# A change to a kernel

A Trainium2 kernel in raw Bass for eight cores. Each change is traced through the code before it is run; then its result is given, and at the end why.

## The inputs

From the reference program:

~~~python
kernel_name = 'mk_sandwich_d1_jaxref_1024_ee0b01'
def setup_inputs(seed: int = 0):
    np.random.seed(seed)
    _w = jnp.asarray
    def _L0_attn_setup():
        import jax, jax.numpy as jnp
        import numpy as np
        DIM = 1024
        def _circ_conv(x, key):
            D = x.shape[-1]
            return jnp.fft.irfft(jnp.fft.rfft(x, axis=-1) * jnp.fft.rfft(key), n=D, axis=-1)
        def _circ_corr(x, key):
            D = x.shape[-1]
            return jnp.fft.irfft(jnp.fft.rfft(x, axis=-1) * jnp.conj(jnp.fft.rfft(key)), n=D, axis=-1)
        key = jax.random.key(seed)
        k0, k1, k2 = jax.random.split(key, 3)
        B, T, D = (4, 2048, DIM)
        x = jax.random.normal(k0, (B, T, D), dtype=jnp.float32)
        bind_key = jax.random.normal(k1, (D,), dtype=jnp.float32) * 0.02
        unbind_key = jax.random.normal(k2, (D,), dtype=jnp.float32) * 0.02
        gate = jnp.ones((1,), dtype=jnp.float32)
        decay = jnp.asarray(0.9, dtype=jnp.float32)
        return {'x': x, 'bind_key': bind_key, 'unbind_key': unbind_key, 'gate': gate, 'decay': decay}
    _L0_attn_in = _L0_attn_setup()
    def _L0_ffn_setup():
        import jax, jax.numpy as jnp
        import numpy as np
        DIM = 1024
        HIDDEN = 3072
        SCALE = 1.0 / 127.0
        def _dequant(w_int, dtype):
            return w_int.astype(dtype) * jnp.asarray(SCALE, dtype)
        key = jax.random.key(seed)
        k_x, k_g, k_u, k_d = jax.random.split(key, 4)
        x = jax.random.normal(k_x, (4, 2048, DIM), dtype=jnp.float32)
        w_gate = jax.random.randint(k_g, (HIDDEN, DIM), -127, 128, dtype=jnp.int32)
        w_up = jax.random.randint(k_u, (HIDDEN, DIM), -127, 128, dtype=jnp.int32)
        w_down = jax.random.randint(k_d, (DIM, HIDDEN), -127, 128, dtype=jnp.int32)
        return {'x': x, 'w_gate': w_gate, 'w_up': w_up, 'w_down': w_down}
    _L0_ffn_in = _L0_ffn_setup()
    _d = {
        "L0_attn_x": _L0_attn_in["x"],
        "L0_attn_bind_key": _L0_attn_in["bind_key"],
        "L0_attn_unbind_key": _L0_attn_in["unbind_key"],
        "L0_attn_gate": _L0_attn_in["gate"],
        "L0_attn_decay": _L0_attn_in["decay"],
        "L0_ffn_w_gate": _L0_ffn_in["w_gate"],
        "L0_ffn_w_up": _L0_ffn_in["w_up"],
        "L0_ffn_w_down": _L0_ffn_in["w_down"],
    }
    _x0 = _d["L0_attn_x"]
    _d["L0_attn_x"] = jax.random.normal(jax.random.fold_in(jax.random.key(seed), 1), (8, 2048, 1024), dtype=_x0.dtype)
    del _x0
    return _d
~~~

## The kernel

This version passes the check below. Lines that stand in the diff are not repeated here, as marked.

~~~python
import numpy as np
from contextlib import ExitStack
import concourse.bass as bass
import concourse.mybir as mybir
from concourse.bass_utils import run_bass_kernel_spmd
F32 = mybir.dt.float32
F16 = mybir.dt.float16
BF16 = mybir.dt.bfloat16
I32 = mybir.dt.int32
AF = mybir.ActivationFunctionType
ALU = mybir.AluOpType
TN = 16
ND = 8
NH = 24
NSLOT = 3
EPS = 1e-5
INV_D = 1.0 / 1024.0
INV127 = 1.0 / 127.0
class Prog:
    def __init__(self, nc, es):
        self.nc, self.es = nc, es
        self.q = {k: [] for k in ("tensor", "vector", "scalar", "gpsimd", "sync")}
        self.sem, self.val, self.seen = {}, {}, {}
        for k in ("tensor", "vector", "scalar", "gpsimd"):
            self.new_sem(k)
    def new_sem(self, name):
        self.sem[name] = self.es.enter_context(self.nc.semaphore("s_" + name))
        self.val[name] = 0
    def wait(self, eng, *toks):
        for tok in toks:
            if tok is None:
                continue
            if isinstance(tok, list):
                self.wait(eng, *tok)
                continue
            name, v = tok
            if self.seen.get((eng, name), 0) >= v:
                continue
            self.seen[(eng, name)] = v
            self.q[eng].append(lambda e, s=self.sem[name], v=v: e.wait_ge(s, v))
    def put(self, eng, fn, *toks, sig=True):
        self.wait(eng, *toks)
        if not sig:
            self.q[eng].append(fn)
            return None
        self.val[eng] += 1
        self.q[eng].append(lambda e, f=fn, s=self.sem[eng]: f(e).then_inc(s, 1))
        return (eng, self.val[eng])
    def dma(self, eng, out, in_, name, *toks):
        if name not in self.sem:
            self.new_sem(name)
        self.wait(eng, *toks)
        self.val[name] += 16
        self.q[eng].append(lambda e, o=out, i=in_, s=self.sem[name]: e.dma_start(out=o, in_=i).then_inc(s, 16))
        return (name, self.val[name])
# ... lines 56 to 64 stand in the diff
    wdt = nc.dram_tensor("wdt", [128, NH * 1024], I32, kind="ExternalInput")
    out = nc.dram_tensor("out", [TN, 128, 1024], F32, kind="ExternalOutput")
    es = ExitStack()
    P = Prog(nc, es)
    top = [16512]
    def at(name, cols, dt, nbytes, off=None):
        if off is None:
            off = top[0]
            top[0] += (nbytes + 31) // 32 * 32
        return nc.alloc_sbuf_tensor_at(name, [128, cols], dt, offset=off), off
    X = [at(f"x{t}", 1024, F32, 4096)[0] for t in range(TN)]
    X2T, _ = at("x2t", 8192, BF16, 16384)
    H, HOFF = [], []
    for e in range(NH):
        h, o = at(f"h{e}", 1024, BF16, 2048)
        H.append(h)
        HOFF.append(o)
    WD, _ = at("wd", NH * 1024, BF16, NH * 2048)
    WGU, WOFF = [], []
    for i in range(NSLOT):
        wt, o = at(f"wgu{i}", 2048, BF16, 4096)
        WGU.append(wt)
        WOFF.append(o)
    V = [at(f"v{i}", 1024, F32, 4096)[0] for i in range(2)]
    X2S, _ = at("x2s", 1024, BF16, 2048)
    SIL = [at(f"sil{i}", 512, BF16, 1024)[0] for i in range(2)]
    G, _ = at("g", 1408, BF16, 2816)
    PW, _ = at("pw", 512, F32, 2048)
    L, _ = at("l", 512, F16, 1024)
    IDN, _ = at("idn", 128, BF16, 256)
    STA, _ = at("sta", 12 * 8, F32, 48 * 8)
# ... lines 96 to 111 stand in the diff
    X2S1, _ = at("x2s1", 1024, BF16, 2048, HOFF[4])
    ps = lambda n, cols, dt: es.enter_context(nc.psum_tensor(n, [128, cols], dt))
# ... lines 114 to 148 stand in the diff
    sq = [None] * TN
    lna = [None] * TN
    x1 = [None] * TN
    c2 = [None] * TN
    sqx = [None] * TN
    ln2 = [None] * TN
# ... lines 155 to 202 stand in the diff
            off = (512 * fc - 128 * a) % 1024
# ... lines 204 to 210 stand in the diff
            retr[t], ln1[t], x1[t - 2] if t >= 2 else None)
# ... lines 212 to 240 stand in the diff
            lna[t], sq[t])
# ... lines 242 to 254 stand in the diff
        old = (x2t[t - 2] if t >= 2 else None) if t < 8 else (x2t[t - 1] if t > 8 else sqx[15])
        x2[t] = P.put("scalar", lambda e: e.activation(
            x2_buf(t)[:], X[t][:], AF.Identity, bias=NB3[:, t:t + 1], scale=R3[:, t:t + 1]), ln2[t], old)
    def x2t_mm(t):
        for d in range(ND):
            x2t[t] = P.put("tensor", lambda e, d=d: e.transpose(
                PT[:, 128 * d:128 * d + 128], x2_buf(t)[:, 128 * d:128 * d + 128], IDN[:]),
                x2[t], ld_idn, free["pt"], sig=(d == ND - 1))
    def evt_op(t, eng, *toks):
        dst = X2T[:].rearrange("p (d t) -> p d t", d=ND)[:, :, 128 * (t % 8):128 * (t % 8) + 128]
        src = PT[:].rearrange("p (d t) -> p d t", d=ND)
        if eng == "scalar":
            evt[t] = P.put("scalar", lambda e: e.activation(dst, src, AF.Identity, bias=0.0, scale=1.0), x2t[t], *toks)
        else:
            evt[t] = P.put("vector", lambda e: e.tensor_copy(dst, src), x2t[t], *toks)
        free["pt"] = evt[t]
    wload = [None] * NH
# ... lines 272 to 279 stand in the diff
    SR = [(PA, 0, "pa0"), (PA, 1, "pa1"), (PS, 0, "ps")]
    def sbank(i):
# ... lines 282 to 359 stand in the diff
                yield e, c
# ... lines 361 to 416 stand in the diff
    def down(hf, tl):
        t = 8 * hf + tl
        pair, keys = dnp[tl % 3]
        c = tl // 4
        ends = []
        for fc in range(2):
            for e in range(NH):
                tok = P.put("tensor", lambda e_, fc=fc, e=e: e_.matmul(
                    pair[:, 512 * fc:512 * fc + 512], H[e][:, 128 * tl:128 * tl + 128],
                    WD[:, 1024 * e + 512 * fc:1024 * e + 512 * fc + 512], start=(e == 0), stop=(e == NH - 1)),
                    ht[(hf, e, c)], wd_tok[e // 4], [free[k] for k in keys], sig=(e == NH - 1))
            ends.append(tok)
            if hf == 0 and fc == 0:
                x2t_mm(8 + tl)
                evt_op(8 + tl, "scalar", dn_start)
        dn_end[(hf, tl)] = ends[1]
        P.put("vector", lambda e: e.bn_stats(STA[:, 12 * (t % 8):12 * (t % 8) + 6], pair[:, 0:512]), ends[0], sig=False)
# ... lines 434 to 462 stand in the diff
        down(1, tl)
    P.wait("sync", store)
    with nc.Block() as block:
        @block.sync
        def _(e):
            for f in P.q["sync"]:
                f(e)
        @block.gpsimd
        def _(e):
            for f in P.q["gpsimd"]:
                f(e)
        @block.vector
        def _(e):
            for f in P.q["vector"]:
                f(e)
        @block.scalar
        def _(e):
            for f in P.q["scalar"]:
                f(e)
        @block.tensor
        def _(e):
            for f in P.q["tensor"]:
                f(e)
    es.close()
    return nc
def kernel(L0_attn_x, L0_attn_bind_key, L0_attn_unbind_key, L0_attn_gate, L0_attn_decay,
           L0_ffn_w_gate, L0_ffn_w_up, L0_ffn_w_down):
    x = np.ascontiguousarray(np.asarray(L0_attn_x), dtype=np.float32)
    b = np.asarray(L0_attn_bind_key)
    u = np.asarray(L0_attn_unbind_key)
    gate = np.asarray(L0_attn_gate).reshape(1)
    decay = np.asarray(L0_attn_decay).reshape(())
    wg = np.asarray(L0_ffn_w_gate)
# ... lines 496 to 506 stand in the diff
    wgt = wg.reshape(NH, 128, ND, 128).transpose(0, 3, 2, 1).reshape(NH, 128, 1024)
    wut = wu.reshape(NH, 128, ND, 128).transpose(0, 3, 2, 1).reshape(NH, 128, 1024)
    wgu_h = np.ascontiguousarray(np.concatenate([wgt, wut], axis=2))
    wdt = np.ascontiguousarray(wd.T.reshape(NH, 128, 1024).transpose(1, 0, 2).reshape(128, NH * 1024))
    nc = build_nc()
# ... lines 512 to 518 stand in the diff
    return np.stack([res.results[c]["out"].reshape(2048, 1024) for c in range(8)], axis=0)
~~~

## The check

Each version is built for the chip and then run in the instruction-level simulator with its race detector on. The run must end, and the outputs must be finite and agree with the reference within bounds. A version can fail by a data race, a semaphore race, a deadlock, NaN or inf, wrong values, a read of memory that it has not written, or a refusal by the build. The simulator fills memory that was never written with NaN and refuses most reads of bytes that still belong to an earlier tile.

## Change 1, to the kernel above

~~~diff
--- before.py
+++ after.py
@@ -56,9 +56,9 @@
 def build_nc():
     nc = bass.Bass("TRN2", target_bir_lowering=False)
     xin = nc.dram_tensor("xin", [TN, 128, 1024], F32, kind="ExternalInput")
-    hbi = nc.dram_tensor("hbi", [128, 1920], F32, kind="ExternalInput")
-    hui = nc.dram_tensor("hui", [128, 1024], F32, kind="ExternalInput")
-    csti = nc.dram_tensor("csti", [128, 1536], F16, kind="ExternalInput")
+    hki = nc.dram_tensor("hki", [128, 789], F32, kind="ExternalInput")
+    csti = nc.dram_tensor("csti", [128, 640], F16, kind="ExternalInput")
+    cspi = nc.dram_tensor("cspi", [128, 512], F16, kind="ExternalInput")
     idni = nc.dram_tensor("idni", [128, 128], BF16, kind="ExternalInput")
     scai = nc.dram_tensor("scai", [128, 2], F32, kind="ExternalInput")
     wgu = nc.dram_tensor("wgu", [NH, 128, 2048], I32, kind="ExternalInput")
@@ -96,16 +96,17 @@
     MV, _ = at("mv", 2 * TN, F32, 8 * TN)
     col = lambda n, w=TN: at(n, w, F32, 4 * w)[0]
     SCA, SIG, LND, S8 = col("sca", 2), col("sig", 1), col("lnd", 1), col("s8", 8)
-    NHF, Z = col("nhf", 1), col("z", 1)
-    R1, NMX, NB1 = col("r1"), col("nmx"), col("nb1")
-    SV, SQV, R2, C2 = col("sv"), col("sqv"), col("r2"), col("c2")
+    Z, NHF = col("z", 1), col("nhf", 1)
+    R1, NB1, NB1S, NMXS = col("r1"), col("nb1"), col("nb1s"), col("nmxs")
+    SV, SQV, R2, NC2 = col("sv"), col("sqv"), col("r2"), col("nc2")
     SX, SQX, R3, NB3 = col("sx"), col("sqx"), col("r3"), col("nb3")
-    TA, TB, TC = col("ta"), col("tb"), col("tc")
+    MA, TA, MB, TB, GF = col("ma"), col("ta"), col("mb"), col("tb"), col("gf")
     assert top[0] <= 229368, top[0]
     LF, _ = at("lf", 512, F32, 2048, HOFF[0])
-    CST, _ = at("cst", 1536, F16, 3072, HOFF[1])
-    HB, _ = at("hb", 1920, BF16, 3840, WOFF[1])
-    HU, _ = at("hu", 1024, BF16, 2048, WOFF[2])
+    CST, _ = at("cst", 640, F16, 1280, HOFF[1])
+    CSP, _ = at("csp", 512, F16, 1024, HOFF[2])
+    HK, _ = at("hk", 789, BF16, 1578, HOFF[3])
+    WARM, _ = at("warm", 512, BF16, 1024, HOFF[5])
     XH = [[at(f"xh{c}_{i}", 1024, F16, 2048, HOFF[b + i])[0] for i in range(4)] for c, b in enumerate((20, 12, 20, 20))]
     ZT = [at(f"zt{c}", 4096, BF16, 8192, HOFF[b])[0] for c, b in enumerate((16, 8, 16, 16))]
     JNK = [at(f"jnk{i}", 1024, BF16, 2048, HOFF[6 + i])[0] for i in range(2)]
@@ -114,35 +115,44 @@
     PA, PB, PC = ps("pa", 1024, F32), ps("pb", 1024, F32), ps("pc", 1024, F32)
     PS = ps("psc", 512, F32)
     PT = ps("pt", 1024, BF16)
+    ld_hk = P.dma("gpsimd", HK[:], hki[:, :], "hk")
+    ld_sca = P.dma("scalar", SCA[:], scai[:, :], "sca")
     ld_cst = P.dma("scalar", CST[:], csti[:, :], "cst")
-    ld_sca = P.dma("scalar", SCA[:], scai[:, :], "sca")
     ld_idn = P.dma("scalar", IDN[:], idni[:, :], "idn")
-    ld_hu = P.dma("gpsimd", HU[:], hui[:, :], "hu")
-    ld_hb = P.dma("gpsimd", HB[:], hbi[:, :], "hb")
-    ld_x = [P.dma("sync", X[t][:], xin[t, :, :], f"x{t}") for t in range(TN)]
+    ld_csp = P.dma("scalar", CSP[:], cspi[:, :], "csp")
+    ld_x = []
+    for t in range(TN):
+        ld_x.append(P.dma("sync", X[t][:], xin[t, :, :], f"x{t}", ld_x[t - 3] if t >= 3 else None))
+    ms_w = P.put("vector", lambda e: e.memset(WARM[:], 0.0))
     ms_nh = P.put("gpsimd", lambda e: e.memset(NHF[:], -0.5))
     ms_z = P.put("vector", lambda e: e.memset(Z[:], 0.0))
+    free = {n: None for n in ("pa0", "pa1", "pb0", "pb1", "pc", "ps", "pt")}
+    def warm(n):
+        for i in range(n):
+            free["pb0"] = P.put("tensor", lambda e: e.matmul(
+                PB[:, 0:512], WARM[:, 0:128], WARM[:], start=True, stop=True), ms_w, sig=(i == n - 1))
     t = P.put("scalar", lambda e: e.activation(SIG[:], SCA[:, 0:1], AF.Sigmoid, bias=Z[:], scale=1.0), ld_sca, ms_z)
     t = P.put("vector", lambda e: e.tensor_scalar(SIG[:], SIG[:], 1e-18, None, ALU.max), t)
     t = P.put("scalar", lambda e: e.activation(LND[:], SIG[:], AF.Ln, bias=Z[:], scale=1.0), t)
-    t = P.put("scalar", lambda e: e.activation(LF[:], CST[:, 0:512], AF.Exp, bias=Z[:], scale=LND[:]), t, ld_cst)
-    tk_pw = P.put("scalar", lambda e: e.activation(PW[:], CST[:, 512:1024], AF.Exp, bias=Z[:], scale=LND[:]))
-    tk_l = P.put("vector", lambda e: e.tensor_tensor(L[:], LF[:], CST[:, 1024:1536], ALU.mult), t)
-    t = None
+    tk_lf = P.put("scalar", lambda e: e.activation(LF[:], CST[:, 0:512], AF.Exp, bias=Z[:], scale=LND[:]), t, ld_cst)
+    warm(10)
     for fc in range(2):
         for a in range(ND):
-            t = P.put("tensor", lambda e, fc=fc, a=a: e.matmul(
-                PC[:, 512 * fc:512 * fc + 512], HU[:, 128 * a:128 * a + 128],
-                HB[:, 128 * a + 512 * fc:128 * a + 512 * fc + 512], start=(a == 0), stop=(a == ND - 1)),
-                ld_hu, ld_hb, sig=(a == ND - 1))
-    pe_g = t
+            pe_g = P.put("tensor", lambda e, fc=fc, a=a: e.matmul(
+                PC[:, 512 * fc:512 * fc + 512], HK[:, 135 * fc + a:135 * fc + a + 128],
+                HK[:, 270 + a:270 + a + 512], start=(a == 0), stop=(a == ND - 1)),
+                ld_hk, sig=(a == ND - 1))
+    warm(10)
     P.put("scalar", lambda e: e.activation(G[:, 0:1024], PC[:], AF.Identity, bias=0.0, scale=SCA[:, 1:2]), pe_g)
     tk_g = P.put("scalar", lambda e: e.activation(G[:, 1024:1408], PC[:, 0:384], AF.Identity, bias=0.0, scale=SCA[:, 1:2]))
+    free["pc"] = tk_g
     st = [None] * TN
     ln1 = [None] * TN
+    ln1s = [None] * TN
     xh = [None] * TN
     scan = [[None] * ND for _ in range(4)]
     zt = [[None] * ND for _ in range(4)]
+    zt0 = None
     s8 = [None] * 4
     retr = [None] * TN
     vv = [None] * TN
@@ -155,48 +165,74 @@
     x2 = [None] * TN
     x2t = [None] * TN
     evt = [None] * TN
-    free = {n: None for n in ("pa0", "pa1", "pb0", "pb1", "pc", "ps", "pt")}
-    free["pc"] = tk_g
     def ln_stats(t):
         P.put("vector", lambda e: e.bn_stats(STA[:, 12 * (t % 8):12 * (t % 8) + 6], X[t][:, 0:512]), ld_x[t], sig=False)
         a = P.put("vector", lambda e: e.bn_stats(STA[:, 12 * (t % 8) + 6:12 * (t % 8) + 12], X[t][:, 512:1024]))
         st[t] = P.put("vector", lambda e: e.bn_aggr(MV[:, 2 * t:2 * t + 2], STA[:, 12 * (t % 8):12 * (t % 8) + 12]), a)
-    def power(dst, src, *toks):
-        return P.put("gpsimd", lambda e: e.tensor_tensor(dst, src, NHF[:], ALU.pow), *toks)
     def ts(dst, src, s1, s2, op0, op1, *toks):
         return P.put("gpsimd", lambda e: e.tensor_scalar(dst, src, s1, s2, op0, op1), *toks)
+    def rpow(dst, src, s1, op0, *toks):
+        a = ts(dst, src, s1, 1.0, op0, ALU.mult, *toks)
+        return P.put("gpsimd", lambda e: e.tensor_tensor(dst, dst, NHF[:], ALU.pow), ms_nh, a)
     def ln1_small(t):
         c = slice(t, t + 1)
-        a = ts(TA[:, c], MV[:, 2 * t + 1:2 * t + 2], EPS, 1.0, ALU.add, ALU.mult, st[t])
-        b = ts(NMX[:, c], MV[:, 2 * t:2 * t + 1], -1.0, 1.0, ALU.mult, ALU.mult)
-        a = power(R1[:, c], TA[:, c], a, ms_nh)
-        ln1[t] = ts(NB1[:, c], NMX[:, c], R1[:, c], 1.0, ALU.mult, ALU.mult, a, b)
-    def xhat(t):
+        a = rpow(R1[:, c], MV[:, 2 * t + 1:2 * t + 2], EPS, ALU.add, st[t])
+        ln1[t] = ts(NB1[:, c], MV[:, 2 * t:2 * t + 1], R1[:, c], -1.0, ALU.mult, ALU.mult, a)
+    def ln1_shift(t):
+        c = slice(t, t + 1)
+        ts(NMXS[:, c], MV[:, 2 * t:2 * t + 1], -1.0 / 32, 1.0, ALU.mult, ALU.mult)
+        ln1s[t] = ts(NB1S[:, c], NB1[:, c], 1.0 / 32, 1.0, ALU.mult, ALU.mult, ln1[t])
+    def xhat(t, eng="gpsimd"):
         ch, i = t // 4, t % 4
         old = scan[0][ND - 1] if ch == 2 else (scan[2][ND - 1] if ch == 3 else None)
-        xh[t] = P.put("gpsimd", lambda e: e.tensor_scalar(
-            XH[ch][i][:], X[t][:], R1[:, t:t + 1], NB1[:, t:t + 1], ALU.mult, ALU.add), ln1[t], old)
+        if eng == "scalar":
+            xh[t] = P.put("scalar", lambda e: e.activation(
+                XH[ch][i][:], X[t][:], AF.Identity, bias=NB1[:, t:t + 1], scale=R1[:, t:t + 1]), ln1[t], old)
+        else:
+            xh[t] = P.put("gpsimd", lambda e: e.tensor_scalar(
+                XH[ch][i][:], X[t][:], R1[:, t:t + 1], NB1[:, t:t + 1], ALU.mult, ALU.add), ln1[t], old)
     def scan_mm(ch, d, bank, key):
         for sg in range(4):
             scan[ch][d] = P.put("tensor", lambda e, sg=sg: e.matmul(
                 bank[:, 128 * sg:512], XH[ch][sg][:, 128 * d:128 * d + 128], L[:, 0:512 - 128 * sg],
                 start=(sg == 0), stop=(sg == 3), skip_group_check=True),
                 tk_l, xh[4 * ch + sg], free[key], sig=(sg == 3))
-    def scan_ev(ch, d, bank, key, eng="vector"):
+    def scan_ev(ch, d, bank, key):
         dst = ZT[ch][:, 512 * d:512 * d + 512]
         old = retr[3] if ch == 2 else (retr[11] if ch == 3 else None)
-        if ch == 0 and eng == "scalar":
-            zt[ch][d] = P.put("scalar", lambda e: e.activation(dst, bank[:], AF.Identity, bias=0.0, scale=1.0), scan[ch][d])
-        elif ch == 0:
-            zt[ch][d] = P.put("vector", lambda e: e.tensor_copy(dst, bank[:]), scan[ch][d])
-        else:
-            zt[ch][d] = P.put("vector", lambda e: e.scalar_tensor_tensor(
-                dst, PW[:], S8[:, d:d + 1], bank[:], ALU.mult, ALU.add), scan[ch][d], tk_pw, s8[ch - 1], old)
+        zt[ch][d] = P.put("vector", lambda e: e.scalar_tensor_tensor(
+            dst, PW[:], S8[:, d:d + 1], bank[:], ALU.mult, ALU.add), scan[ch][d], tk_pw, s8[ch - 1], old)
         free[key] = zt[ch][d]
         if d == ND - 1 and ch < 3:
-            s8[ch] = P.put("vector", lambda e: e.tensor_copy(
-                S8[:].rearrange("p (d o) -> p d o", o=1),
-                ZT[ch][:].rearrange("p (d t) -> p d t", d=ND)[:, :, 511:512]), zt[ch])
+            s8_op(ch, zt[ch])
+    def s8_op(ch, toks):
+        s8[ch] = P.put("vector", lambda e: e.tensor_copy(
+            S8[:].rearrange("p (d o) -> p d o", o=1),
+            ZT[ch][:].rearrange("p (d t) -> p d t", d=ND)[:, :, 511:512]), toks)
+    def scan_first():
+        for d in range(ND):
+            tok = P.put("tensor", lambda e, d=d: e.matmul(
+                PA[:, 128 * d:128 * d + 128], XH[0][0][:, 128 * d:128 * d + 128], L[:, 0:128],
+                start=True, stop=True), tk_l, xh[0], sig=(d == ND - 1))
+        z = P.put("scalar", lambda e: e.activation(
+            ZT[0][:].rearrange("p (d t) -> p d t", d=ND)[:, :, 0:128], PA[:].rearrange("p (d t) -> p d t", d=ND),
+            AF.Identity, bias=0.0, scale=1.0), tok)
+        free["pa0"] = free["pa1"] = z
+        return z
+    def scan_next(d, bank, key, eng):
+        for sg in range(4):
+            lo, off = (0, 128) if sg == 0 else (128 * sg - 128, 0)
+            tok = P.put("tensor", lambda e, sg=sg, lo=lo, off=off: e.matmul(
+                bank[:, lo:384], XH[0][sg][:, 128 * d:128 * d + 128], L[:, off:off + 384 - lo],
+                start=(sg == 0), stop=(sg == 3), skip_group_check=True),
+                tk_l, xh[sg], free[key], sig=(sg == 3))
+        scan[0][d] = tok
+        dst = ZT[0][:, 512 * d + 128:512 * d + 512]
+        if eng == "scalar":
+            zt[0][d] = P.put("scalar", lambda e: e.activation(dst, bank[:, 0:384], AF.Identity, bias=0.0, scale=1.0), tok)
+        else:
+            zt[0][d] = P.put("vector", lambda e: e.tensor_copy(dst, bank[:, 0:384]), tok)
+        free[key] = zt[0][d]
     def retr_mm(t, fc, pair, keys):
         ch, i = t // 4, t % 4
         for a in range(ND):
@@ -204,7 +240,7 @@
             retr[t] = P.put("tensor", lambda e, a=a, off=off: e.matmul(
                 pair[:, 512 * fc:512 * fc + 512], ZT[ch][:, 512 * a + 128 * i:512 * a + 128 * i + 128],
                 G[:, off:off + 512], start=(a == 0), stop=(a == ND - 1)),
-                zt[ch][a], tk_g, [free[k] for k in keys], sig=(a == ND - 1))
+                zt0 if t == 0 else zt[ch][a], tk_g, [free[k] for k in keys], sig=(a == ND - 1))
     def v_op(t, pair, keys):
         vv[t] = P.put("vector", lambda e: e.scalar_tensor_tensor(
             V[t % 2][:], X[t][:], R1[:, t:t + 1], pair[:], ALU.mult, ALU.add, accum_out=SV[:, t:t + 1]),
@@ -212,29 +248,21 @@
         for k in keys:
             free[k] = vv[t]
     jtok = [None, None, None]
+    jseq = []
     def junk(t):
         i = len(jseq) % 2 if t < 8 else 2
         jseq.append(i)
         return i, (JNK[i] if i < 2 else X2S)
-    jseq = []
     def sq_op(t):
         i, jnk = junk(t)
         jtok[i] = sq[t] = P.put("scalar", lambda e: e.activation(
-            jnk[:], V[t % 2][:], AF.Square, bias=NB1[:, t:t + 1], scale=1.0, accum_out=SQV[:, t:t + 1]),
-            vv[t], x2t[6] if t >= 8 else None, jtok[i])
-    def rstd_small(t, s, s2, shift, rdst, *toks):
+            jnk[:], V[t % 2][:], AF.Square, bias=NB1S[:, t:t + 1], scale=1.0 / 32, accum_out=SQV[:, t:t + 1]),
+            vv[t], ln1s[t], x2t[6] if t >= 8 else None, jtok[i])
+    def lna_small(t):
         c = slice(t, t + 1)
-        a = ts(TA[:, c], s[:, c], INV_D, shift[:, c], ALU.mult, ALU.add, *toks)
-        b = ts(TB[:, c], TA[:, c], TA[:, c], -1.0, ALU.mult, ALU.mult, a)
-        b = ts(TC[:, c], s2[:, c], INV_D, TB[:, c], ALU.mult, ALU.add, b)
-        b = ts(TC[:, c], TC[:, c], EPS, 1.0, ALU.add, ALU.mult, b)
-        return power(rdst[:, c], TC[:, c], b), a
-    def lna_small(t):
-        lna[t], _ = rstd_small(t, SV, SQV, NB1, R2, sq[t], vv[t])
-    def c2_small(t):
-        c = slice(t, t + 1)
-        a = ts(TB[:, c], SV[:, c], -INV_D, 1.0, ALU.mult, ALU.mult, lna[t])
-        c2[t] = ts(C2[:, c], TB[:, c], R2[:, c], 1.0, ALU.mult, ALU.mult, a)
+        a = ts(MA[:, c], SV[:, c], INV_D, NB1[:, c], ALU.mult, ALU.add, vv[t])
+        a = ts(TA[:, c], MA[:, c], MA[:, c], EPS, ALU.mult, ALU.subtract, a)
+        lna[t] = rpow(R2[:, c], SQV[:, c], TA[:, c], ALU.subtract, a, sq[t])
     def x1_op(t):
         x1[t] = P.put("vector", lambda e: e.scalar_tensor_tensor(
             X[t][:], V[t % 2][:], R2[:, t:t + 1], X[t][:], ALU.mult, ALU.add, accum_out=SX[:, t:t + 1]),
@@ -242,13 +270,14 @@
     def sqx_op(t):
         i, jnk = junk(t)
         jtok[i] = sqx[t] = P.put("scalar", lambda e: e.activation(
-            jnk[:], X[t][:], AF.Square, bias=NMX[:, t:t + 1], scale=1.0, accum_out=SQX[:, t:t + 1]), x1[t], jtok[i])
+            jnk[:], X[t][:], AF.Square, bias=NMXS[:, t:t + 1], scale=1.0 / 32, accum_out=SQX[:, t:t + 1]), x1[t], jtok[i])
     def ln2_small(t):
         c = slice(t, t + 1)
-        r, _ = rstd_small(t, SX, SQX, NMX, R3, sqx[t], c2[t])
-        r = ts(R3[:, c], R3[:, c], INV127, 1.0, ALU.mult, ALU.mult, r)
-        a = ts(TB[:, c], SX[:, c], -INV_D, 1.0, ALU.mult, ALU.mult)
-        ln2[t] = ts(NB3[:, c], TB[:, c], R3[:, c], 1.0, ALU.mult, ALU.mult, r, a)
+        c2[t] = ts(NC2[:, c], SV[:, c], INV_D, R2[:, c], ALU.mult, ALU.mult, lna[t])
+        a = ts(MB[:, c], SX[:, c], INV_D, MV[:, 2 * t:2 * t + 1], ALU.mult, ALU.subtract, x1[t])
+        a = ts(TB[:, c], MB[:, c], MB[:, c], EPS, ALU.mult, ALU.subtract, a)
+        a = rpow(R3[:, c], SQX[:, c], TB[:, c], ALU.subtract, a, sqx[t])
+        ln2[t] = ts(NB3[:, c], SX[:, c], -INV_D, R3[:, c], ALU.mult, ALU.mult, a)
     def x2_buf(t):
         return X2S1 if (t < 8 and t % 2 == 1) else X2S
     def x2_op(t):
@@ -272,8 +301,7 @@
     upend = {}
     def load_w(hf, e):
         i = (hf * NH + e) % NSLOT
-        old = upend.get(hf * NH + e - NSLOT, pe_g)
-        wload[e] = P.dma("gpsimd", WGU[i][:], wgu[e, :, :], f"wg{i}", old)
+        wload[e] = P.dma("gpsimd", WGU[i][:], wgu[e, :, :], f"wg{i}", upend.get(hf * NH + e - NSLOT))
     wd_tok = []
     def load_wd(i):
         wd_tok.append(P.dma("gpsimd", WD[:, 4096 * i:4096 * i + 4096], wdt[:, 4096 * i:4096 * i + 4096], f"wd{i}"))
@@ -282,78 +310,99 @@
         ten, h, key = SR[i % 3]
         return ten[:, 512 * h:512 * h + 512], key
     RP = [(PC, ["pc"]), (PB, ["pb0", "pb1"])]
+    ln_stats(0)
+    ln1_small(0)
+    xhat(0)
+    ln_stats(1)
+    tk_l = P.put("vector", lambda e: e.tensor_tensor(L[:, 0:128], LF[:, 0:128], CST[:, 512:640], ALU.mult), tk_lf)
+    tk_l = P.put("vector", lambda e: e.tensor_copy(L[:, 128:512], LF[:, 128:512]))
+    ln1_small(1)
+    xhat(1, "scalar")
+    scan_first_done = scan_first()
+    zt0 = scan_first_done
+    ln_stats(2)
+    ln1_small(2)
+    xhat(2)
+    ln_stats(3)
+    ln1_small(3)
+    xhat(3, "scalar")
+    tk_pw = P.put("scalar", lambda e: e.activation(PW[:], CSP[:], AF.Exp, bias=Z[:], scale=LND[:]), ld_csp)
+    for fc in range(2):
+        retr_mm(0, fc, *RP[0])
     for t in range(4):
+        ln1_shift(t)
+    ln_stats(4)
+    ln1_small(4)
+    xhat(4)
+    ln_stats(5)
+    ln1_small(5)
+    xhat(5)
+    v_op(0, *RP[0])
+    for d in range(ND):
+        b, key = sbank(d)
+        scan_next(d, b, key, "vector" if d % 2 else "scalar")
+        if d == 2:
+            sq_op(0)
+            lna_small(0)
+    s8_op(0, zt[0])
+    x1_op(0)
+    ln1_shift(4)
+    ln1_shift(5)
+    sqx_op(0)
+    ln2_small(0)
+    for t in (6, 7):
         ln_stats(t)
         ln1_small(t)
         xhat(t)
-    for d in range(ND):
-        b, k = sbank(d)
-        scan_mm(0, d, b, k)
-        scan_ev(0, d, b, k, "scalar" if d % 2 == 0 else "vector")
-    for t in (4, 5):
-        ln_stats(t)
-        ln1_small(t)
-        xhat(t)
-    def step(k):
-        if 1 <= k:
-            sqx_op(k - 1)
-            ln2_small(k - 1)
+        ln1_shift(t)
+    for k in range(1, 8):
+        for fc in range(2):
+            retr_mm(k, fc, *RP[k % 2])
+        if k >= 2:
+            x2t_mm(k - 2)
         v_op(k, *RP[k % 2])
         sq_op(k)
         lna_small(k)
-        if k >= 1:
-            x2_op(k - 1)
-    for k in range(8):
-        for fc in range(2):
-            retr_mm(k, fc, *RP[k % 2])
-        step(k)
+        x2_op(k - 1)
         if k >= 2:
-            x2t_mm(k - 2)
-            evt_op(k - 2, "scalar")
-        if k < 2:
-            ln_stats(6 + k)
-            ln1_small(6 + k)
-            xhat(6 + k)
-        x1_op(k)
-        c2_small(k)
-        if k == 2:
-            for d in range(ND):
-                b, key = sbank(ND + d)
+            evt_op(k - 2, "vector")
+        if k in (2, 3):
+            for d in range(4 * k - 8, 4 * k - 4):
+                b, key = sbank(d)
                 scan_mm(1, d, b, key)
                 scan_ev(1, d, b, key)
+        x1_op(k)
+        sqx_op(k)
+        ln2_small(k)
         if k == 3:
             for e in range(NSLOT):
                 load_w(0, e)
         if k >= 4:
             ln_stats(4 + k)
             ln1_small(4 + k)
+            ln1_shift(4 + k)
             xhat(4 + k)
     silt = [None, None]
     ht = {}
-    def slot(hf, n, e, c):
+    dn_end = {}
+    def products(hf, n, e, c, half):
         s = (hf * NH + e) % NSLOT
         ten, k0, k1 = ((PA, "pa0", "pa1"), (PB, "pb0", "pb1"))[(n + hf) % 2]
         ev = [evt[8 * hf + 4 * c + i] for i in range(4)]
-        for half, key in ((0, k0), (1, k1)):
-            for d in range(ND):
-                tok = P.put("tensor", lambda e_, d=d, half=half: e_.matmul(
-                    ten[:, 512 * half:512 * half + 512], WGU[s][:, 1024 * half + 128 * d:1024 * half + 128 * d + 128],
-                    X2T[:, 1024 * d + 512 * c:1024 * d + 512 * c + 512], start=(d == 0), stop=(d == ND - 1)),
-                    wload[e], ev, free[key], sig=(d == ND - 1))
-            if half == 0:
-                tg = tok
-        tu = tok
-        upend[hf * NH + e] = tu
-        sil = SIL[n % 2]
-        tsil = P.put("scalar", lambda e_: e_.activation(sil[:], ten[:, 0:512], AF.Silu, bias=Z[:], scale=1.0), tg, silt[n % 2])
-        free[k0] = tsil
-        th = P.put("vector", lambda e_: e_.scalar_tensor_tensor(
-            H[e][:, 512 * c:512 * c + 512], sil[:], INV127, ten[:, 512:1024], ALU.mult, ALU.mult),
-            tsil, tu, dn_end.get((hf - 1, 4 * c + 3)))
-        silt[n % 2] = th
-        free[k1] = th
-        ht[(hf, e, c)] = th
-    dn_end = {}
+        for d in range(ND):
+            tok = P.put("tensor", lambda e_, d=d: e_.matmul(
+                ten[:, 512 * half:512 * half + 512], WGU[s][:, 1024 * half + 128 * d:1024 * half + 128 * d + 128],
+                X2T[:, 1024 * d + 512 * c:1024 * d + 512 * c + 512], start=(d == 0), stop=(d == ND - 1)),
+                wload[e], ev, free[(k0, k1)[half]], sig=(d == ND - 1))
+        if half == 0:
+            silt[n % 2] = P.put("scalar", lambda e_: e_.activation(
+                SIL[n % 2][:], ten[:, 0:512], AF.Silu, bias=Z[:], scale=INV127), tok, silt[n % 2])
+            free[k0] = silt[n % 2]
+        else:
+            upend[hf * NH + e] = tok
+            ht[(hf, e, c)] = silt[n % 2] = free[k1] = P.put("vector", lambda e_: e_.scalar_tensor_tensor(
+                H[e][:, 512 * c:512 * c + 512], SIL[n % 2][:], INV127 * INV127, ten[:, 512:1024], ALU.mult, ALU.mult),
+                silt[n % 2], tok, dn_end.get((hf - 1, 4 * c + 3)))
     def order():
         for c in range(2):
             for e in range(NSLOT):
@@ -361,56 +410,47 @@
         for e in range(NSLOT, NH):
             for c in range(2):
                 yield e, c
-    items = {}
-    n = 3
+    work = {}
+    def put_at(n, half, fn):
+        work.setdefault((n, half), []).append(fn)
+    SB = [(PC[:, 0:512], "pc"), (PC[:, 512:1024], "pc1"), (PS[:], "ps")]
+    free["pc1"] = free["pc"]
+    def scan_item(ch, d):
+        b, key = SB[d % 3]
+        scan_mm(ch, d, b, key)
+        scan_ev(ch, d, b, key)
+    def retr_item(t, fc):
+        retr_mm(t, fc, PC, ["pc", "pc1"])
+        if fc == 1:
+            v_op(t, PC, ["pc", "pc1"])
+            sq_op(t)
+            lna_small(t)
+    put_at(0, 1, lambda: (x2t_mm(6), evt_op(6, "vector")))
+    put_at(2, 0, lambda: (x2t_mm(7), evt_op(7, "vector")))
+    n = 4
     for ch in (2, 3):
-        for d in range(0, ND, 2):
-            items[n] = [("s", ch, d), ("s", ch, d + 1)]
-            n += 1
+        for d in range(ND):
+            put_at(n + d // 2, d % 2, lambda ch=ch, d=d: scan_item(ch, d))
+        n += 4
         for t in range(4 * ch, 4 * ch + 4):
-            items[n] = [("r", t, 0)]
-            items[n + 1] = [("r", t, 1)]
+            put_at(n, 1, lambda t=t: retr_item(t, 0))
+            put_at(n + 1, 1, lambda t=t: retr_item(t, 1))
+            put_at(n + 2, 1, lambda t=t: x1_op(t))
+            put_at(n + 3, 0, lambda t=t: (sqx_op(t), ln2_small(t)))
             n += 2
-    later = {}
-    def at_slot(m, fn):
-        later.setdefault(m, []).append(fn)
     for t in range(12, 16):
-        m = 4 + 2 * (t - 12)
-        at_slot(m, lambda t=t: ln_stats(t))
-        at_slot(m, lambda t=t: ln1_small(t))
-        at_slot(max(m, 9), lambda t=t: xhat(t))
-    sqx_op(7)
-    ln2_small(7)
+        put_at(9 + 2 * (t - 12), 0, lambda t=t: (ln_stats(t), ln1_small(t), ln1_shift(t), xhat(t)))
     x2_op(7)
     for n, (e, c) in enumerate(order()):
-        slot(0, n, e, c)
-        if c == 1 and e + NSLOT < NH:
-            load_w(0, e + NSLOT)
-        if e in (3, 6, 9, 12, 15, 18) and c == 1:
-            load_wd(len(wd_tok))
-        for fn in later.pop(n, []):
-            fn()
-        if n == 0:
-            x2t_mm(6)
-            evt_op(6, "scalar")
-        if n == 2:
-            x2t_mm(7)
-            evt_op(7, "scalar")
-        for it in items.get(n, []):
-            if it[0] == "s":
-                _, ch, d = it
-                scan_mm(ch, d, PS[:], "ps")
-                scan_ev(ch, d, PS[:], "ps")
-            else:
-                _, t, fc = it
-                retr_mm(t, fc, PC, ["pc"])
-                if fc == 1:
-                    v_op(t, PC, ["pc"])
-                    sq_op(t)
-                    lna_small(t)
-                    at_slot(n + 1, lambda t=t: (x1_op(t), c2_small(t)))
-                    at_slot(n + 2, lambda t=t: (sqx_op(t), ln2_small(t)))
-    dnp = [(PC, ["pc"]), (PA, ["pa0", "pa1"]), (PB, ["pb0", "pb1"])]
+        for half in range(2):
+            products(0, n, e, c, half)
+            if half == 1 and c == 1 and e + NSLOT < NH:
+                load_w(0, e + NSLOT)
+            if half == 1 and e in (3, 6, 9, 12, 15, 18) and c == 1:
+                load_wd(len(wd_tok))
+            for fn in work.pop((n, half), []):
+                fn()
+    dnp = [(PC, ["pc", "pc1"]), (PA, ["pa0", "pa1"]), (PB, ["pb0", "pb1"])]
     fin = [None] * TN
     obuf = [None, None]
     store = []
@@ -434,29 +474,29 @@
         a = P.put("vector", lambda e: e.bn_stats(STA[:, 12 * (t % 8) + 6:12 * (t % 8) + 12], pair[:, 512:1024]), ends[1])
         a = P.put("vector", lambda e: e.bn_aggr(MV[:, 2 * t:2 * t + 2], STA[:, 12 * (t % 8):12 * (t % 8) + 12]), a)
         s = slice(t, t + 1)
-        b = ts(TA[:, s], MV[:, 2 * t + 1:2 * t + 2], EPS, 1.0, ALU.add, ALU.mult, a)
-        b = power(R1[:, s], TA[:, s], b)
-        g = ts(TB[:, s], MV[:, 2 * t:2 * t + 1], R1[:, s], -1.0, ALU.mult, ALU.mult, b)
-        g = ts(NB1[:, s], TB[:, s], C2[:, s], 1.0, ALU.add, ALU.mult, g, c2[t])
+        b = rpow(R1[:, s], MV[:, 2 * t + 1:2 * t + 2], EPS, ALU.add, a)
+        g = ts(GF[:, s], MV[:, 2 * t:2 * t + 1], R1[:, s], NC2[:, s], ALU.mult, ALU.add, b, c2[t])
         o = V[tl % 2]
-        y = P.put("scalar", lambda e: e.activation(o[:], pair[:], AF.Identity, bias=NB1[:, s], scale=R1[:, s]), g, obuf[tl % 2])
+        for lo, hi in (((0, 512), (512, 1024)) if t == TN - 1 else ((0, 1024),)):
+            y = P.put("scalar", lambda e, lo=lo, hi=hi: e.activation(
+                o[:, lo:hi], pair[:, lo:hi], AF.Identity, bias=0.0, scale=R1[:, s]), b, obuf[tl % 2])
+            fin[t] = P.put("vector", lambda e, lo=lo, hi=hi: e.scalar_tensor_tensor(
+                X[t][:, lo:hi], o[:, lo:hi], GF[:, s], X[t][:, lo:hi], ALU.subtract, ALU.add), y, g)
+            store.append(P.dma("sync", out[t, :, lo:hi], X[t][:, lo:hi], f"st{t}", fin[t]))
         for k in keys:
             free[k] = y
-        fin[t] = P.put("vector", lambda e: e.tensor_tensor(X[t][:], X[t][:], o[:], ALU.add), y)
         obuf[tl % 2] = fin[t]
-        store.append(P.dma("sync", out[t, :, :], X[t][:], f"st{t}", fin[t]))
     dn_start = upend[NH - 1]
     x2_op(8)
     for tl in range(8):
-        if tl < 7:
-            pass
         down(0, tl)
         if tl < 7:
             x2_op(9 + tl)
         if tl < NSLOT:
             load_w(1, tl)
     for n, (e, c) in enumerate(order()):
-        slot(1, n, e, c)
+        for half in range(2):
+            products(1, n, e, c, half)
         if c == 1 and e + NSLOT < NH:
             load_w(1, e + NSLOT)
     for tl in range(8):
@@ -496,11 +536,13 @@
     wu = np.asarray(L0_ffn_w_up)
     wd = np.asarray(L0_ffn_w_down)
     q = np.arange(128)[:, None]
-    hbi = np.ascontiguousarray(b[(q + np.arange(1920)[None, :]) % 1024])
-    hui = np.ascontiguousarray(u[(q + np.arange(1024)[None, :]) % 1024])
+    n = np.arange(135)[None, :]
+    hki = np.ascontiguousarray(np.concatenate(
+        [u[(8 * q + n) % 1024], u[(8 * q + n + 512) % 1024], b[(8 * q + np.arange(519)[None, :]) % 1024]], axis=1))
     jj = np.arange(512)[None, :]
     csti = np.ascontiguousarray(np.concatenate(
-        [np.maximum(jj - q, 0), np.broadcast_to(jj + 1, (128, 512)), jj >= q], axis=1).astype(np.float16))
+        [np.maximum(jj - q, 0), jj[:, :128] >= q], axis=1).astype(np.float16))
+    cspi = np.ascontiguousarray(np.broadcast_to(jj + 1, (128, 512)).astype(np.float16))
     idni = np.eye(128, dtype=np.float32).astype(mybir.dt.np(BF16))
     scai = np.ascontiguousarray(np.concatenate(
         [np.broadcast_to(decay, (128, 1)), np.broadcast_to(gate, (128, 1))], axis=1).astype(np.float32))
@@ -512,7 +554,7 @@
     in_maps = []
     for c in range(8):
         in_maps.append(dict(
-            xin=x[c].reshape(TN, 128, 1024), hbi=hbi, hui=hui, csti=csti, idni=idni, scai=scai,
+            xin=x[c].reshape(TN, 128, 1024), hki=hki, csti=csti, cspi=cspi, idni=idni, scai=scai,
             wgu=wgu_h, wdt=wdt,
         ))
     res = run_bass_kernel_spmd(nc, in_maps, core_ids=list(range(8)))
~~~

### Trace

1. The diff in order.
 - Inputs: `hki` 789 columns, `csti` 640, new `cspi` 512.
 - Columns: C2, NMX and TC go; NB1S, NMXS, NC2, MA, MB, GF come. HB/HU leave the WGU slots; CSP, HK, WARM alias HOFF[2], [3], [5].
 - Start-up: throttled `ld_x`, warm matmuls into PB, a new G product.
 - Statistics: `rpow`, `ln1_shift`, 1/32-scaled squares, `lna_small`, `ln2_small`.
 - Scan: `scan_first`, `scan_next`, `s8_op`; `xhat` gains a scalar form.
 - Weights: `load_w` drops `pe_g`.
 - Loops: a new prologue, `products` by halves, `work` by (n, half), key "pc1".
 - Tail: GF, and two pieces with two stores for t = 15.

2. Space is near the limit. 16512 + X 65536 + X2T 16384 + H 49152 + WD 49152 + WGU 12288 + V 8192 + X2S 2048 + SIL 2048 + G 2816 + PW 2048 + L 1024 + IDN 256 + STA 384 + MV 128 gives 227968. SCA, SIG, LND, S8, Z and NHF take 192, then 17 columns of 64 take 1088: 229248, under 229368.

3. Does the new G product match? Old: sum over k of u[k+m]·b[k+512fc+j]. New: k = 8q+a, with u[k+m+512fc]·b[k+j]. At fc=1 the difference of indices is j-m-512, equal to j-m+512 modulo 1024. The last read is 277+512 = 789, the exact width. The F32 to BF16 load is issued from gpsimd, which the Trainium skill's DMA page requires for a cast.

4. Who writes the aliased bytes? HK is read by the PE before any product; H[3] is written after `tok` from the PE. CSP and CST are read by scalar (and CST by vector) long before H[1], H[2], whose writer waits on a later scalar value. WARM is memset under `ms_w`, and H[5] follows later PE tokens. JNK has its last write in `sqx_op(7)`, before H[6]. X2S1's last reader, `x2t_mm(7)`, is at n=2, while H[4] starts at n=8. WGU has no alias left, so dropping `pe_g` loses nothing.

5. L: the first 128 columns use the mask; columns 128 to 511 always have j >= q, so a copy is equal. `tk_l` is the later vector token and covers both increments.

6. `scan_first` writes eight 128-column pieces over PA's two banks, each start and stop, nothing accumulated across pieces. Scalar copies to columns 0:128 of each ZT block. `scan_next`, sg=0: `L[:, 128:512]`, 384 wide; sg=1: lo 0, L 0:384; sg=3: lo 256, L 0:128. These are output columns 128 to 511. It waits `free["pa0"]`, set to the scalar copy. `retr_mm(0)` waits `zt0`; t=1 waits every `zt[0][a]`.

7. Can the prologue lock? Scalar runs LF, G, xhat(1), the PA copy, xhat(3), PW. PE runs warm, G, warm, scan_first, retr 0, scan_next. scan_first needs xh[0] from gpsimd and `tk_l` from vector, which needs only LF. scan_next needs xh[3], after the PA copy. `sq_op(0)` waits `vv[0]`, queued on vector before its scan copies. No cycle appears.

8. Formulas. SQV is the mean square of V+NB1; TA = MA² - EPS; SQV - TA is variance plus EPS. SQX likewise, with shift MV's mean. NMXS has no token in `sqx_op`, but scalar already waited `ln1s[t]`, a higher count of the same gpsimd semaphore. x2 loses 1/127; Silu gains `scale=INV127` and H takes INV127². In the tail o - (mu·r + NC2) + X equals the old expression.

9. Middle loop, k=2: PE retr 2, x2t 0; vector v 2, evt 0, scans 0 to 3, x1 2. x2(1) has no older reader; x2(2) at k=3 waits x2t[0]. Chunk 1 scans rotate over PA and PS, while retr uses PC and PB.

10. FFN work. "pc1" copies v_op(6)'s token. Chunk 2 scans occupy n=4..7, retr 8..11 take n=8..15, chunk 3 takes 16..19, retr 12..15 take 20..27, and sqx 15 is at n=29. `retr_item` waits both PC keys. xhat(12) at n=9 finds scan[2][7] from n=7; xhat(15) at n=15 precedes n=16. ZT3 waits retr[11] from n=15. H[16] starts at n=32, after retr 15. evt[6], evt[7] exist before n=3, and all `work` keys fall below 48.

11. Tail data. `y` waits `b`, which follows both bn_stats through bn_aggr, so scalar does not meet vector in the pair's banks. For t = 15 the pieces 0:512 and 512:1024 are disjoint in o and X. MV is overwritten only after ln2, x2, x2t and evt in chain. No data race shows.

12. Tail semaphores. `store.append(P.dma("sync", out[t, :, lo:hi], X[t][:, lo:hi], f"st{t}", fin[t]))` runs twice at t = 15. `dma` creates "st15" once; the tokens are ("st15", 16) and ("st15", 32). Does anything order the first completion before the second issue? The second waits only `fin[15]`, a vector count. Sync waits on no store before the end, so both may be in flight.

13. Then `P.wait("sync", store)` unpacks the list in order: seen is 0, so wait_ge(st15, 16) is queued, then wait_ge(st15, 32). The Trainium skill's DMA page says up to 16 engines finish independently, completion is not FIFO per issuing engine, and two in-flight DMAs on one semaphore can fill the count for each other. So the wait for 16 can be met by increments of either store. The wait for 32 makes the final state safe, yet the first wait stays ambiguous.

14. Is this shared with older reuse? "wg0" to "wg2" are reused, but each reload waits `upend`, a PE token whose matmul waited the prior load. Every other store has one DMA per name. Only st15 has two unordered increments.

15. The arithmetic, aliases and banks close; the riskiest of them, ZT and XH reuse, is closed by the `old` tokens. What remains is st15, present on every schedule: a semaphore race is forecast, reported at the end of the run. Residual doubt is whether the detector objects to a first wait that a stronger one follows.

Verdict before the run: it fails with a semaphore race (chance of passing: 20 in 100).

### Result

The version failed with a semaphore race.

~~~text
SemaphoreRace: SP (I-231) waits for semaphore $149 s_st15 >= 16, which can be met by SP (I-213) (incremented it to 16) and also by SP (I-215) (incremented it to 32): on hardware the wait may pass after either.
~~~

## Trying a fix

Steps 12 and 13 found it: the loop over `lo, hi` issues two unordered stores on `s_st15` for t = 15. I-213 raises it to 16 and I-215 to 32, while the final `P.wait("sync", store)` has I-231 wait for 16. Here each piece gets its own semaphore; naming it by `lo` keeps both stores free to overlap.

~~~diff
--- before.py
+++ after.py
@@ -483,5 +483,5 @@
             fin[t] = P.put("vector", lambda e, lo=lo, hi=hi: e.scalar_tensor_tensor(
                 X[t][:, lo:hi], o[:, lo:hi], GF[:, s], X[t][:, lo:hi], ALU.subtract, ALU.add), y, g)
-            store.append(P.dma("sync", out[t, :, lo:hi], X[t][:, lo:hi], f"st{t}", fin[t]))
+            store.append(P.dma("sync", out[t, :, lo:hi], X[t][:, lo:hi], f"st{t}_{lo}", fin[t]))
         for k in keys:
             free[k] = y
~~~

Every store now has a semaphore that only it raises, to 16, so each final wait has one possible source. Tiles 0 to 14 keep one store each under a name such as st0_0, and t = 15 gets st15_0 and st15_512. One semaphore is added, about 50 in all. The weight and x names are untouched. The remaining risk is a numerical or race fault reported only after this one, though the trace closes those parts. Chance of passing: 90 in 100.

The patched version passed the check.

The run confirms that the separate names end the race and that the rest of change 1 passes this check; the patched version was not run on a chip. The patch adds no order and gives up nothing, since the two stores may still overlap. No other printed place needs mending: the `wg` reloads wait on `upend`, and `wd` and `x` names are used once each.

## Why change 1 failed

The rule: an increment that a wait does not count is safe if it is ordered after the wait, or after the increments that the wait counted. Neither held between the two halves' stores. Before the change, one store per `t` meant one increment per name.

A chip would likely not be harmed (not run): nothing stands on the sync queue between the two waits, the halves are disjoint, and the stronger wait needs both full increments.

The trace in hindsight. The forecast was right, and steps 12 and 13 decided it. The byte total recounts to 229248, which is 120 under the assert, and the printed `work` keys do stay below 48. Step 15's doubt, whether a following stronger wait excuses the first, is settled: it does not. The patched version keeps the aliases, formulas and scan split of steps 3 to 11, so the check accepts them in the simulator; that settles nothing about the chip.

To carry over. When one DMA is split into several pieces under a name built from the loop index, check whether the pieces share a semaphore and whether any wait asks for less than the total while they are in flight together. A later wait for the total may make the data safe, yet the checker still refuses the intermediate wait.
